# A change to a kernel

A Trainium2 kernel in raw Bass for eight cores. Each change is traced through the code before it is run; then its result is given, and at the end why.

## The inputs

From the reference program:

~~~python
kernel_name = 'mk_hybrid_d1_jaxref_r8_ac3e63'
~~~

The reference program's inputs, by name, type and shape, before any split over the cores:

~~~text
L0_attn_a_x: float32 [16, 512, 128]
L0_attn_a_qkv_w: float32 [128, 384]
L0_attn_a_qkv_b: float32 [384]
L0_attn_a_out_w: float32 [128, 128]
L0_attn_a_out_b: float32 [128]
L0_attn_b_qkv_w: float32 [128, 384]
L0_attn_b_qkv_b: float32 [384]
L0_attn_b_out_w: float32 [128, 128]
L0_attn_b_out_b: float32 [128]
L0_ffn_ln_gamma: float32 [128]
L0_ffn_ln_beta: float32 [128]
L0_ffn_fc1_q: int32 [128, 512]
L0_ffn_fc1_scales: float32 [1, 512]
L0_ffn_fc1_bias: float32 [512]
L0_ffn_fc2_q: int32 [512, 128]
L0_ffn_fc2_scales: float32 [4, 128]
L0_ffn_fc2_bias: float32 [128]
~~~

## The kernel

This version passes the check below.

~~~python
from contextlib import ExitStack
import concourse.bass as bass
from concourse import mybir
from concourse.alu_op_type import AluOpType as ALU
F32 = mybir.dt.float32
BF16 = mybir.dt.bfloat16
I32 = mybir.dt.int32
ACT = mybir.ActivationFunctionType
AX_X = mybir.AxisListType.X
P = 128
CORES = 8
BATCH, TOK, D = 16, 512, 128
SEQS = BATCH // CORES
HEADS, HD = 16, 8
ROT = HD // 2
FF = 512
LAYERS = 2
ITEMS = LAYERS * SEQS
HALVES = 2 * ITEMS
R = TOK // P
HR = R // 2
HT = TOK // 2
FC = FF // P
GROUPS = 4 * HALVES
STEPS = 4 * GROUPS
TERMS = 8
MAX_TERM = TERMS - 1
MAX_PARTS = 4
MAX_ROWS = 4 * MAX_PARTS
VCOLS = 32
VROW = HEADS * VCOLS + VCOLS
SCALE = HD ** -0.5
EPS = 1e-5
PAIRS_SWAPPED = [p ^ ROT for p in range(32)]
VEC_RING, ACT_RING, PBUF = 3, 4, 4
ROPE_ON_VECTOR = (0,)
SUM_ON_VECTOR = (0, 1)
SPLIT_ON_VECTOR = (0, 1)
LOADS = ((0, 2), (2, 4), (4, 8))
PICKED = (0, 2)
PICKS = LOADS[0][1]
WARM_UP = (11, 47)
WARM_STEPS = 11
PART_DMAS = 5
LAG, GAP = 9, 8
MAX_T, O_T = 2.6, 2.85
PV_T = 1.75
V_FIRST = 3.2
BEFORE = {"ln_stat": -1, "ln_in": 1, "x_t": 1.5, "qk": 3.5, "swap": 5.5, "rope": 5.5, "rope_sum": 6.55,
          "split_hi": 9.5, "split_rest": 9.6, "first_parts": 7.7, "split_mid": 10.5, "split_lo": 12.1,
          "other_parts": 12, "stack": 13, "v": 4.5}
BY_ITEM = ("first_parts", "other_parts", "stack")
SECOND_SEQUENCE = (4, 14)
BEHIND = {"x_biased": -6, "attn_t": 2.5, "out": 4, "ln_post": 5.5, "h_t": 8.5, "fc1": 10.5, "fc1_b": 11.5,
          "silu": 11.5, "silu_b": 12.6, "x2_base": 13.5, "fc2": 13.5, "next": 17.5}
SOON = (1, 3)
BEHIND_SOON = {"x_biased": -6, "attn_t": 2, "out": 3, "ln_post": 4, "h_t": 6.5, "fc1": 7.5, "fc1_b": 8.7, "silu": 9.5,
               "silu_b": 10.5, "x2_base": 7, "fc2": 11.5, "next": 12.5}
BEFORE_SOON = {"ln_stat": -0.9, "ln_in": 0.9, "x_t": 3, "qk": 4.2, "swap": 5, "rope": 6.2, "rope_sum": 6.25,
               "split_hi": 9, "split_rest": 9.6, "first_parts": 7.5, "split_mid": 10.6, "split_lo": 11.1,
               "other_parts": 11.5, "stack": 12.5, "v": 10}
def max_step(m):
    return m + (GAP if m >= STEPS // 2 else 0)
def exp_step(e):
    return max_step(e) + LAG
def schedule():
    jobs = []
    def at(time, kind, *index):
        jobs.append((time, len(jobs), (kind,) + index))
    def before(time, kind, u):
        if kind not in BY_ITEM:
            at(time, kind, u)
        elif u % 2:
            at(time, kind, u // 2)
    def gather(time, item):
        for pair in range(PICKS if item in PICKED else 0):
            for side in (1, 0):
                at(time + pair, "pick", item, pair, side)
    at(-50, "warm_up", 0)
    for n, kind in enumerate(BEFORE):
        for u in range(2):
            before(n - 40 if kind != "v" else V_FIRST + u, kind, u)
        if kind == "x_t":
            at(n - 40, "pick_tables")
        if kind == "qk":
            at(n - 40, "warm_up", 1)
    at(-2, "prepare")
    for m in range(WARM_STEPS):
        at(max_step(m) + 0.32, "spin", "before", 2)
    at(max_step(STEPS // 2) + 0.25, "spin", "beside", 10)
    for m in range(STEPS // 2, STEPS // 2 + LAG):
        if max_step(m) > exp_step(STEPS // 2 - 1) + PV_T:
            at(max_step(m) + 0.32, "spin", "between", 2)
    last = exp_step(STEPS - 1)
    for dt in (0, 1):
        at(last + dt, "spin", "beside", 4)
    for dt, n in ((0.05, 4), (BEHIND_SOON["attn_t"] + 0.15, 3), (BEHIND_SOON["ln_post"] + 2.45, 6),
                  (BEHIND_SOON["h_t"] + 0.15, 2), (BEHIND_SOON["silu"] + 0.05, 2), (BEHIND_SOON["silu_b"] + 0.05, 6)):
        at(last + O_T + dt, "spin", "after", n)
    gather(-0.1, 0)
    for m in range(STEPS):
        at(max_step(m) + 0.3, "max", m)
        at(exp_step(m), "exp", m)
        at(exp_step(m | 1) + PV_T, "pv", m)
    for n in range(GROUPS):
        last = 4 * n + 3
        at(max_step(last) + 0.35, "split_max", n)
        at(max_step(last) + MAX_T, "max_t", n)
        if n % 2:
            at(exp_step(last) + PV_T + 0.05, "o_copy", n // 2)
            at(exp_step(last) + O_T, "o_t", n // 2)
    starts = {2 + n: SECOND_SEQUENCE[n] for n in range(2)}
    for u in range(HALVES):
        t = exp_step(16 * u + 15) + O_T
        behind = BEHIND_SOON if u in SOON else BEHIND
        for kind, dt in behind.items():
            if kind in ("fc1", "silu"):
                at(t + dt + 0.1, kind, u, 0)
            elif kind in ("fc1_b", "silu_b"):
                at(t + dt + 0.1, kind[:-2], u, 1)
            elif kind == "fc2" and u == HALVES - 2:
                at(exp_step(STEPS - 1) + O_T + BEHIND["out"] + 0.2, kind, u)
            elif kind != "next":
                at(t + dt + 0.1, kind, u)
        if u + 4 < HALVES:
            starts[u + 4] = t + behind["next"]
        else:
            at(t + BEHIND["next"] + 10, "store", u)
    for u, t in starts.items():
        for kind, dt in (BEFORE_SOON if u - 4 in SOON else BEFORE).items():
            before(t + dt + 0.1, kind, u)
            if kind == "other_parts" and u % 2:
                gather(t + dt + 0.2, u // 2)
    return [job for _, _, job in sorted(jobs)]
JOBS = schedule()
def places(uses):
    return {use: n for n, use in enumerate(use for job in JOBS for use in uses(job))}
VEC = places(lambda job: [job + (0,), job + (1,)] if job[0] == "max" else
             [job] if job[0] in ("v", "o_t", "out", "fc2") or job[0] == "pick" and job[3] == 0 else [])
ACTQ = places(lambda job: [job + (0,), job + (1,)] if job[0] == "exp" else
              [job] if job[0] in ("x_t", "qk", "max_t", "attn_t", "h_t", "fc1") or job[0] == "pick" and job[3] == 1 else [])
def term_slots(side, n):
    return slice(n, MAX_TERM, 3) if side else slice(3 * n, min(3 * n + 3, MAX_TERM))
def half_of(u):
    item, h = divmod(u, 2)
    return item, item % SEQS, item // SEQS, h
def spread(ap, n):
    return ap.unsqueeze(1).broadcast_to([ap.shape[0], n, ap.shape[1]])
def hybrid_layers(nc, x, w_attn, b_qk, b_v, b_out, gamma, beta, fc1_q, fc1_s, fc1_b, fc2_q, fc2_s, fc2_b,
                  cos_t, sin_t, ident_t, max_row_t, out):
    with ExitStack() as ctx:
        def sb(name, shape, dt=F32):
            return ctx.enter_context(nc.sbuf_tensor(name, shape, dt))
        def ps(name, shape, dt=F32):
            return ctx.enter_context(nc.psum_tensor(name, shape, dt))
        def sem(name):
            return ctx.enter_context(nc.semaphore(name))
        qk_dram = nc.dram_tensor("qk_dram", (2, P, TERMS, TOK), BF16, kind="Internal").ap()
        ident = sb("ident", [P, P])
        ident_bf = sb("ident_bf", [P, P], BF16)
        picker = sb("picker", [P, 2, 3, PICKS, P // TERMS, TERMS], BF16)
        max_row = sb("max_row", [P, 1])
        cos_sb = sb("cos_sb", [P, TOK])
        sin_sb = sb("sin_sb", [P, TOK])
        w_sb = sb("w_sb", [P, LAYERS, 4, D])
        qk_bias = sb("qk_bias", [P, LAYERS, 2])
        v_bias = sb("v_bias", [P, LAYERS, D])
        out_bias = sb("out_bias", [P, LAYERS, D])
        gamma_sb = sb("gamma_sb", [P, 1])
        beta_sb = sb("beta_sb", [P, 1])
        q1_int = sb("q1_int", [P, FF], I32)
        q2_int = sb("q2_int", [P, FC, D], I32)
        s1 = sb("s1", [P, FF])
        s2 = sb("s2", [P, FC, D])
        w1 = sb("w1", [P, FF])
        w2 = sb("w2", [P, FC, D])
        fc1_bias = sb("fc1_bias", [P, FC])
        fc2_bias = sb("fc2_bias", [P, D])
        fc2_bias_half = sb("fc2_bias_half", [P, D])
        neg_half = sb("neg_half", [P, HR])
        fill = sb("fill", [P, 2, HT], BF16)
        x_all = sb("x_all", [P, SEQS, R, D])
        stats_in = sb("stats_in", [P, 2, HR, 6])
        mv_in = sb("mv_in", [P, 2, HR, 2])
        var_in = sb("var_in", [P, 2, HR])
        rstd_in = sb("rstd_in", [P, 2, HR])
        xn = sb("xn", [P, 2, HR, D])
        xnT = sb("xnT", [P, 2, TOK])
        lin = sb("lin", [P, 2, 2, HT])
        swapped = sb("swapped", [P, 2, 2, HT])
        rope_a = sb("rope_a", [P, 2, 2, HT])
        rope_b = sb("rope_b", [P, 2, 2, HT])
        rotated = sb("rotated", [P, 2, 2, HT])
        rest = sb("rest", [P, 2, 2, HT])
        parts = sb("parts", [P, 2, 3, TOK], BF16)
        qk_stack = [sb(f"qk_stack{i}", [P, 2, HEADS // 2, TOK], BF16) for i in range(2)]
        q_stack, k_stack = [[stack[:, side] for stack in qk_stack] for side in range(2)]
        v_sb = [sb(f"v_sb{i}", [P, R, VROW]) for i in range(2)]
        neg_max = sb("neg_max", [P, 2, HR, 2, 2])
        max_parts = sb("max_parts", [P, 2, HR, 2, MAX_PARTS, 2], BF16)
        max_rest = sb("max_rest", [P, HR, 2, 2])
        max_rows = sb("max_rows", [MAX_ROWS, 2, HT], BF16)
        probs = sb("probs", [P, PBUF, 2, 2, HT])
        o_sb = sb("o_sb", [P, 2, HT])
        l_inv = sb("l_inv", [P, 2, HR, 8])
        attn = sb("attn", [P, 2, HR, D])
        attnT = sb("attnT", [P, 2, HT])
        x_biased = sb("x_biased", [P, 2, HR, D])
        x1 = sb("x1", [P, 2, HR, D])
        stats_post = sb("stats_post", [P, 2, HR, 6])
        mv_post = sb("mv_post", [P, 2, HR, 2])
        var_post = sb("var_post", [P, 2, 2, HR])
        rstd_post = sb("rstd_post", [P, 2, 2, HR])
        hn = sb("hn", [P, 2, HR, D])
        h0 = sb("h0", [P, HR, D])
        x1_h0 = sb("x1_h0", [P, HR, D])
        x2_base = sb("x2_base", [P, 2, HR, D])
        hT = sb("hT", [P, 2, HT])
        fc1_y = sb("fc1_y", [P, FC, HT])
        fc1_t = sb("fc1_t", [P, FC, HT])
        act_sb = sb("act_sb", [P, 2, FC, HT])
        vec_bank = [ps(f"vec_bank{i}", [P, TOK]) for i in range(VEC_RING)]
        act_bank = [ps(f"act_bank{i}", [P, TOK]) for i in range(ACT_RING)]
        o_bank = ps("o_bank", [P, TOK])
        ident_loaded = sem("ident_loaded")
        x_loaded = [sem(f"x_loaded{i}") for i in range(SEQS)]
        w_loaded = sem("w_loaded")
        tables_loaded = sem("tables_loaded")
        const_loaded = sem("const_loaded")
        picker_cleared = sem("picker_cleared")
        picker_ready = sem("picker_ready")
        v_cleared = sem("v_cleared")
        pool_setup = sem("pool_setup")
        fill_ready = sem("fill_ready")
        fill_written = sem("fill_written")
        ident_bf_ready = sem("ident_bf_ready")
        ffn_weights = sem("ffn_weights")
        vec_filled = sem("vec_filled")
        vec_read = sem("vec_read")
        act_filled = sem("act_filled")
        act_read = sem("act_read")
        ln_in_stat = sem("ln_in_stat")
        ln_in_rstd = sem("ln_in_rstd")
        xn_ready = sem("xn_ready")
        rope_products = [sem(f"rope_products{i}") for i in range(2)]
        swapped_ready = sem("swapped_ready")
        rope_sum = [sem(f"rope_sum{i}") for i in range(2)]
        qk_hi = [sem(f"qk_hi{i}") for i in range(2)]
        qk_split = [sem(f"qk_split{i}") for i in range(2)]
        parts_written = sem("parts_written")
        k_loaded = [sem(f"k_loaded{i}") for i in range(len(LOADS))]
        q_loaded = [sem(f"q_loaded{i}") for i in range(len(LOADS) + 1)]
        max_split = sem("max_split")
        rows_loaded = [sem(f"rows_loaded{i}") for i in range(2)]
        pv_done = sem("pv_done")
        o_copied = sem("o_copied")
        l_inverted = sem("l_inverted")
        x_biased_done = sem("x_biased_done")
        ln_post_stat = sem("ln_post_stat")
        ln_post_rstd = sem("ln_post_rstd")
        hn_ready = sem("hn_ready")
        x2_base_done = sem("x2_base_done")
        tanh_done = sem("tanh_done")
        silu_done = sem("silu_done")
        stored = sem("stored")
        block = ctx.enter_context(nc.Block())
        N_CONST, N_TABLES = 10, 3
        def x_half(seq, h):
            return x_all[:, seq, HR * h:HR * h + HR, :]
        def flat(ap):
            return ap.rearrange("p r d -> p (r d)")
        def x_ready(eng, u):
            _, seq, layer, _ = half_of(u)
            if layer == 0:
                eng.wait_ge(x_loaded[seq], 16)
            else:
                eng.wait_ge(vec_read, VEC["fc2", u - 4] + 1)
        def loads(i, item):
            gathered = i < len(LOADS) and LOADS[i][0] < PICKS
            return sum(not (gathered and n in PICKED) for n in range(item + 1))
        def stack_free(eng, item):
            if item >= 2:
                eng.wait_ge(act_filled, ACTQ["exp", 32 * (item - 1) - 1, 1] + 1)
        def v_heads(i):
            halves = v_sb[i][:, :, :].rearrange("p r (o x) -> p r o x", o=2)[:, :, :, 0:HEADS // 2 * VCOLS]
            return halves.rearrange("p r o (m c) -> p r o m c", c=VCOLS)
        def part(u, n):
            return parts[:, :, n, HT * (u % 2):HT * (u % 2) + HT]
        def rope(eng, u):
            h = u % 2
            cols = slice(HT * h, HT * h + HT)
            if u == 0:
                eng.wait_ge(tables_loaded, 16 * N_TABLES)
            eng.wait_ge(act_read, ACTQ["qk", u] + 1)
            if u >= 2:
                eng.wait_ge(rope_sum[h], u // 2)
            eng.tensor_tensor(rope_a[:, h], lin[:, h], spread(cos_sb[:, cols], 2), ALU.mult).then_inc(rope_products[h], 1)
            eng.wait_ge(swapped_ready, u + 1)
            eng.tensor_tensor(rope_b[:, h], swapped[:, h], spread(sin_sb[:, cols], 2), ALU.mult)\
                .then_inc(rope_products[h], 1)
        def rope_add(eng, u):
            h = u % 2
            eng.wait_ge(rope_products[h], 2 * (u // 2) + 2)
            if u >= 2:
                eng.wait_ge(qk_split[h], 3 * (u // 2))
            eng.tensor_tensor(rotated[:, h], rope_a[:, h], rope_b[:, h], ALU.add).then_inc(rope_sum[h], 1)
        def split_rest(eng, u):
            h = u % 2
            eng.wait_ge(qk_hi[h], u // 2 + 1)
            eng.tensor_tensor(rest[:, h], rotated[:, h], part(u, 0), ALU.subtract).then_inc(qk_split[h], 1)
        def split_lo(eng, u):
            h = u % 2
            eng.wait_ge(qk_split[h], 3 * (u // 2) + 2)
            eng.tensor_tensor(part(u, 2), rest[:, h], part(u, 1), ALU.subtract).then_inc(qk_split[h], 1)
        @block.sync
        def _(sp):
            def query_part_out(n, t, m):
                sp.dma_start(qk_dram[0, :, t:t + m, :], parts[:, 0, n:n + 1].to_broadcast([P, m, TOK]))\
                    .then_inc(parts_written, 16)
            def first_parts_out(item):
                if item:
                    for i, loaded in enumerate(k_loaded):
                        sp.wait_ge(loaded, 16 * loads(i, item - 1))
                    for i, loaded in enumerate(q_loaded):
                        sp.wait_ge(loaded, 16 * loads(i, item - 1))
                for hi in qk_hi:
                    sp.wait_ge(hi, item + 1)
                query_part_out(0, 0, 3)
                sp.dma_start(qk_dram[1, :, 6, :], parts[:, 1, 0]).then_inc(parts_written, 16)
            def other_parts_out(item):
                for split in qk_split:
                    sp.wait_ge(split, 3 * item + 2)
                query_part_out(1, 3, 3)
                for split in qk_split:
                    sp.wait_ge(split, 3 * item + 3)
                sp.dma_start(qk_dram[1, :, 0:6, :].rearrange("p (o n) t -> p o (n t)", o=2),
                             parts[:, 1].rearrange("p n t -> p (n t)").unsqueeze(1).broadcast_to([P, 2, 3 * TOK]))\
                    .then_inc(parts_written, 16)
                query_part_out(2, 6, 1)
            def stack_in(item):
                if item == 0:
                    sp.wait_ge(fill_written, 32)
                stack_free(sp, item)
                sp.wait_ge(parts_written, 16 * PART_DMAS * (item + 1))
                src = qk_dram.rearrange("w (p s d) t n -> (s d t) w p n", s=2, d=HD)
                stack = qk_stack[item % 2]
                low, high = slice(0, HT), slice(HT, TOK)
                picked = PICKS if item in PICKED else 0
                for i, (first, end) in enumerate(LOADS):
                    if first < picked:
                        continue
                    sp.dma_start(stack[:, 1, first:end, :], src[:, 1, first:end, :]).then_inc(k_loaded[i], 16)
                    sp.dma_start(stack[:, 0, first:end, low], src[:, 0, first:end, low]).then_inc(q_loaded[i], 16)
                sp.dma_start(stack[:, 0, picked:, high], src[:, 0, picked:, high]).then_inc(q_loaded[len(LOADS)], 16)
            sp.dma_start(x_all[:, 0].rearrange("p r d -> p (r d)"), x[0]).then_inc(x_loaded[0], 16)
            sp.dma_start(ident[:, :], ident_t).then_inc(ident_loaded, 16)
            sp.dma_start(w_sb[:, 0], w_attn[0]).then_inc(w_loaded, 16)
            sp.dma_start(qk_bias[:, :, :], b_qk.rearrange("l k w -> k l w")).then_inc(w_loaded, 16)
            sp.dma_start(cos_sb[:, :], cos_t).then_inc(tables_loaded, 16)
            sp.dma_start(sin_sb[:, :], sin_t).then_inc(tables_loaded, 16)
            sp.dma_start(max_row[:, :], max_row_t).then_inc(tables_loaded, 16)
            sp.dma_start(v_bias[:, :, :].rearrange("p l n -> p (l n)"), b_v.to_broadcast([P, LAYERS * D]))\
                .then_inc(w_loaded, 16)
            sp.wait_ge(fill_ready, 2)
            for s in range(2):
                sp.dma_start(qk_dram[s, :, MAX_TERM, :].rearrange("p (h n) -> p h n", h=2), spread(fill[:, s, :], 2))\
                    .then_inc(fill_written, 16)
            for seq in range(1, SEQS):
                sp.dma_start(x_all[:, seq].rearrange("p r d -> p (r d)"), x[seq]).then_inc(x_loaded[seq], 16)
            for layer in range(1, LAYERS):
                sp.dma_start(w_sb[:, layer], w_attn[layer]).then_inc(const_loaded, 16)
            for dst, src in (
                (out_bias[:, :, :].rearrange("p l n -> p (l n)"), b_out.to_broadcast([P, LAYERS * D])),
                (q1_int[:, :], fc1_q), (s1[:, :], fc1_s.to_broadcast([P, FF])),
                (q2_int[:, :, :], fc2_q.rearrange("(c p) n -> p c n", p=P)),
                (s2[:, :, :].rearrange("p c n -> p (c n)"), fc2_s.to_broadcast([P, FF])),
                (fc1_bias[:, :], fc1_b), (fc2_bias[:, :], fc2_b.to_broadcast([P, D])),
                (gamma_sb[:, :], gamma), (beta_sb[:, :], beta),
            ):
                sp.dma_start(dst, src).then_inc(const_loaded, 16)
            for job in JOBS:
                kind, u = job[0], job[1] if len(job) > 1 else None
                if kind == "first_parts":
                    first_parts_out(u)
                elif kind == "other_parts":
                    other_parts_out(u)
                elif kind == "stack":
                    stack_in(u)
                elif kind == "store":
                    _, seq, _, h = half_of(u)
                    sp.wait_ge(vec_read, VEC["fc2", u] + 1)
                    sp.dma_start(out[seq, :, HT * h:HT * h + HT], flat(x_half(seq, h))).then_inc(stored, 16)
            sp.wait_ge(stored, 16 * HALVES // LAYERS)
        @block.tensor
        def _(pe):
            def vec_slot(job):
                n = VEC[job]
                if n >= VEC_RING:
                    pe.wait_ge(vec_read, n + 1 - VEC_RING)
                return vec_bank[n % VEC_RING]
            def act_slot(use):
                n = ACTQ[use]
                if n >= ACT_RING:
                    pe.wait_ge(act_read, n + 1 - ACT_RING)
                return act_bank[n % ACT_RING]
            def transpose_half(dst, src):
                for r in range(HR):
                    mm = nc.tensor.transpose(dst[:, r * P:(r + 1) * P], src[:, r, :], ident[:, :])
                return mm
            def score_max(m):
                item, qt, a, g = m // 32, 2 * (m // 16 % 2) + m // 2 % 2, m % 2, m // 4 % 4
                for i, (first, _) in enumerate(LOADS):
                    if m % 32 == 2 * first and not (item in PICKED and first < PICKS):
                        pe.wait_ge(k_loaded[i], 16 * loads(i, item))
                        pe.wait_ge(q_loaded[i], 16 * loads(i, item))
                if m % 32 == 16:
                    pe.wait_ge(q_loaded[len(LOADS)], 16 * (item + 1))
                if item in PICKED and m % 32 < PICKS:
                    pe.wait_ge(act_read, ACTQ["pick", item, m % 32, 1] + 1)
                    pe.wait_ge(vec_read, VEC["pick", item, m % 32, 0] + 1)
                for s in range(2):
                    rows = slice(64 * s, 64 * s + 64)
                    nc.tensor.matmul(vec_slot(("max", m, s))[:, :], q_stack[item % 2][rows, 2 * g + a, qt * P:(qt + 1) * P],
                                     k_stack[item % 2][rows, 2 * g + a, :], start=True, stop=True).then_inc(vec_filled, 1)
            def score_exp(e):
                item, h, g, kc, n = e // 32, e // 16 % 2, e // 4 % 4, e % 4, e // 4
                if kc == 0:
                    pe.wait_ge(rows_loaded[n % 2], 16 * (n // 2 + 1))
                banks = [act_slot(("exp", e, s)) for s in range(2)]
                for a in range(2):
                    for s in range(2):
                        rows = slice(64 * s, 64 * s + 64)
                        mm = nc.tensor.matmul(banks[s][:, a * HT:(a + 1) * HT],
                                              k_stack[item % 2][rows, 2 * g + a, kc * P:(kc + 1) * P],
                                              q_stack[item % 2][rows, 2 * g + a, h * HT:(h + 1) * HT],
                                              start=True, stop=True)
                        if a == 1:
                            mm.then_inc(act_filled, 1)
            def weighted_sum(e):
                item, g, kc, n = e // 32, e // 4 % 4, e % 4, e // 4
                if e % 32 == 0:
                    pe.wait_ge(vec_read, VEC["v", 2 * item + 1] + 1)
                odd = n % 2
                if kc == 0 and not odd and n:
                    pe.wait_ge(o_copied, n // 2)
                pe.wait_ge(act_read, ACTQ["exp", e, 1] + 1)
                for a in range(2):
                    for s in range(2):
                        j = 2 * a + s
                        col = HEADS // 2 * VCOLS * odd + VCOLS * (4 * (g // 2) + j)
                        mm = nc.tensor.matmul(o_bank[32 * j:32 * j + 32, 0:HT], v_sb[item % 2][:, kc, col:col + VCOLS],
                                              probs[:, e % PBUF, s, a, :], start=kc == 0 and not odd,
                                              stop=kc == R - 1 and odd == 1)
                mm.then_inc(pv_done, 1)
            for job in JOBS:
                kind, u = job[0], job[1] if len(job) > 1 else None
                if kind == "warm_up":
                    pe.wait_ge(fill_ready, 2)
                    if u:
                        pe.wait_ge(act_read, ACTQ["qk", 1] + 1)
                    for _ in range(WARM_UP[u]):
                        nc.tensor.matmul(o_bank[:, :], fill[:, 0, 0:P], fill[:, :, :].rearrange("p s n -> p (s n)"),
                                         start=True, stop=True)
                elif kind == "spin":
                    _, place, count = job
                    if place == "between":
                        pe.wait_ge(o_copied, GROUPS // 4)
                    elif place == "after":
                        pe.wait_ge(o_copied, GROUPS // 2)
                    for _ in range(count):
                        if place == "beside":
                            nc.tensor.matmul(o_bank[:, HT:TOK], fill[:, 0, 0:P], fill[:, 0, :], start=False, stop=False,
                                             skip_group_check=True)
                        else:
                            nc.tensor.matmul(o_bank[:, :], fill[:, 0, 0:P], fill[:, :, :].rearrange("p s n -> p (s n)"),
                                             start=True, stop=True)
                elif kind == "pick":
                    _, item, pair, side = job
                    if job == ("pick", PICKED[0], 0, 1):
                        pe.wait_ge(picker_ready, 6)
                    for split in qk_split:
                        pe.wait_ge(split, 3 * (item + 1))
                    bank = act_slot(job) if side else vec_slot(job)
                    for n in range(3):
                        mm = nc.tensor.matmul(bank[:, :], picker[:, side, n, pair].rearrange("p a t -> p (a t)"),
                                              parts[:, side, n, :], start=n == 0, stop=n == 2)
                    mm.then_inc(act_filled if side else vec_filled, 1)
                elif kind == "max":
                    score_max(u)
                elif kind == "exp":
                    score_exp(u)
                elif kind == "pv":
                    weighted_sum(u)
                elif kind == "max_t":
                    if u == 0:
                        pe.wait_ge(ident_bf_ready, 1)
                    pe.wait_ge(max_split, 4 * (u + 1))
                    bank = act_slot(job)[:, 0:HT // 2].bitcast(BF16)
                    for r in range(HR):
                        mm = nc.tensor.transpose(bank[0:MAX_ROWS, r * P:(r + 1) * P],
                                                 max_parts[:, u % 2, r].rearrange("p s n a -> p (s n a)"), ident_bf[:, :])
                    mm.then_inc(act_filled, 1)
                elif kind == "o_t":
                    pe.wait_ge(o_copied, u + 1)
                    bank = vec_slot(job)
                    for r in range(HR):
                        mm = nc.tensor.transpose(bank[:, r * P:(r + 1) * P], o_sb[:, u % 2, r * P:(r + 1) * P],
                                                 ident[:, :])
                    mm.then_inc(vec_filled, 1)
                elif kind == "x_t":
                    if u == 0:
                        pe.wait_ge(ident_loaded, 16)
                    pe.wait_ge(xn_ready, u + 1)
                    transpose_half(act_slot(job), xn[:, u % 2]).then_inc(act_filled, 1)
                elif kind == "qk":
                    item, _, layer, h = half_of(u)
                    if item == 0:
                        pe.wait_ge(w_loaded, 48)
                    elif item == SEQS:
                        pe.wait_ge(const_loaded, 16 * N_CONST)
                    pe.wait_ge(act_read, ACTQ["x_t", u] + 1)
                    bank = act_slot(job)
                    for i in range(2):
                        mm = nc.tensor.matmul(bank[:, i * HT:(i + 1) * HT], w_sb[:, layer, i, :],
                                              xnT[:, item % 2, h * HT:(h + 1) * HT], start=True, stop=True)
                    mm.then_inc(act_filled, 1)
                elif kind == "v":
                    item, _, layer, h = half_of(u)
                    bank = vec_slot(job)
                    for r in range(HR):
                        t = (HR * h + r) * P
                        mm = nc.tensor.matmul(bank[:, r * P:(r + 1) * P], xnT[:, item % 2, t:t + P],
                                              w_sb[:, layer, 2, :], start=True, stop=True)
                    mm.then_inc(vec_filled, 1)
                elif kind == "attn_t":
                    pe.wait_ge(vec_read, VEC["o_t", 2 * u + 1] + 1)
                    transpose_half(act_slot(job), attn[:, u % 2]).then_inc(act_filled, 1)
                elif kind == "out":
                    _, _, layer, _ = half_of(u)
                    pe.wait_ge(act_read, ACTQ["attn_t", u] + 1)
                    bank = vec_slot(job)
                    for r in range(HR):
                        mm = nc.tensor.matmul(bank[:, r * P:(r + 1) * P], attnT[:, u % 2, r * P:(r + 1) * P],
                                              w_sb[:, layer, 3, :], start=True, stop=True)
                    mm.then_inc(vec_filled, 1)
                elif kind == "h_t":
                    pe.wait_ge(hn_ready, u + 1)
                    transpose_half(act_slot(job), hn[:, u % 2]).then_inc(act_filled, 1)
                elif kind == "fc1":
                    if u == 0:
                        pe.wait_ge(ffn_weights, 4)
                    pe.wait_ge(act_read, ACTQ["h_t", u] + 1)
                    bank = act_slot(job)
                    for i in range(2):
                        c = 2 * job[2] + i
                        mm = nc.tensor.matmul(bank[:, i * HT:(i + 1) * HT], w1[:, c * P:(c + 1) * P], hT[:, u % 2, :],
                                              start=True, stop=True)
                    mm.then_inc(act_filled, 1)
                elif kind == "fc2":
                    pe.wait_ge(silu_done, 2 * (u + 1))
                    bank = vec_slot(job)
                    for r in range(HR):
                        for c in range(FC):
                            mm = nc.tensor.matmul(bank[:, r * P:(r + 1) * P], act_sb[:, u % 2, c, r * P:(r + 1) * P],
                                                  w2[:, c, :], start=c == 0, stop=c == FC - 1)
                    mm.then_inc(vec_filled, 1)
        @block.scalar
        def _(act):
            for job in JOBS:
                kind, u = job[0], job[1] if len(job) > 1 else None
                if job in ACTQ:
                    act.wait_ge(act_filled, ACTQ[job] + 1)
                if kind == "exp":
                    if u >= PBUF:
                        act.wait_ge(pv_done, u + 1 - PBUF)
                    for s in range(2):
                        n = ACTQ["exp", u, s]
                        act.wait_ge(act_filled, n + 1)
                        nc.scalar.activation(probs[:, u % PBUF, s].rearrange("p a n -> p (a n)"),
                                             act_bank[n % ACT_RING][:, :], ACT.Exp, scale=SCALE).then_inc(act_read, 1)
                elif kind == "max_t":
                    if u >= 2:
                        act.wait_ge(rows_loaded[u % 2], 16 * (u // 2))
                    bank = act_bank[ACTQ[job] % ACT_RING][:, 0:HT // 2].bitcast(BF16)
                    nc.scalar.copy(max_rows[:, u % 2, :], bank[0:MAX_ROWS, :]).then_inc(act_read, 1)
                    half, g = divmod(u, 4)
                    item, _, _, h = half_of(half)
                    act.wait_ge(act_read, ACTQ[job] + 1)
                    act.dma_start(q_stack[item % 2][MAX_TERM::2 * TERMS, 2 * g:2 * g + 2, HT * h:HT * h + HT],
                                  max_rows[:, u % 2, :]).then_inc(rows_loaded[u % 2], 16)
                elif kind == "o_copy":
                    act.wait_ge(pv_done, 8 * (u + 1))
                    if u >= 2:
                        act.wait_ge(vec_filled, VEC["o_t", u - 2] + 1)
                    nc.scalar.copy(o_sb[:, u % 2, :], o_bank[:, 0:HT]).then_inc(o_copied, 1)
                elif kind == "x_t":
                    item, _, _, h = half_of(u)
                    if u >= 4:
                        act.wait_ge(vec_filled, VEC["v", u - 4] + 1)
                    nc.scalar.copy(xnT[:, item % 2, h * HT:(h + 1) * HT], act_bank[ACTQ[job] % ACT_RING][:, 0:HT])\
                        .then_inc(act_read, 1)
                elif kind == "qk":
                    _, _, layer, _ = half_of(u)
                    if u == 0:
                        act.wait_ge(w_loaded, 48)
                    if u >= 2:
                        act.wait_ge(rope_products[u % 2], 2 * (u // 2))
                    bank = act_bank[ACTQ[job] % ACT_RING]
                    for i in range(2):
                        ev = nc.scalar.activation(lin[:, u % 2, i, :], bank[:, i * HT:(i + 1) * HT], ACT.Identity,
                                                  bias=qk_bias[:, layer, i:i + 1])
                    ev.then_inc(act_read, 1)
                elif kind == "pick" and job[3] == 1:
                    _, item, pair, _ = job
                    if item == PICKED[0]:
                        act.wait_ge(tables_loaded, 16 * N_TABLES)
                    stack_free(act, item)
                    nc.scalar.activation(k_stack[item % 2][:, pair, :], act_bank[ACTQ[job] % ACT_RING][:, :], ACT.Identity,
                                         bias=max_row[:, 0:1]).then_inc(act_read, 1)
                elif kind == "split_hi":
                    if u >= 2 and u // 2 - 1 in PICKED:
                        act.wait_ge(act_filled, ACTQ["pick", u // 2 - 1, PICKS - 1, 1] + 1)
                        act.wait_ge(vec_filled, VEC["pick", u // 2 - 1, PICKS - 1, 0] + 1)
                    if u >= 2:
                        act.wait_ge(parts_written, 16 * PART_DMAS * (u // 2))
                    act.wait_ge(rope_sum[u % 2], u // 2 + 1)
                    nc.scalar.copy(part(u, 0), rotated[:, u % 2]).then_inc(qk_hi[u % 2], 1)
                elif kind == "attn_t":
                    if u >= 2:
                        act.wait_ge(vec_filled, VEC["out", u - 2] + 1)
                    nc.scalar.copy(attnT[:, u % 2, :], act_bank[ACTQ[job] % ACT_RING][:, 0:HT]).then_inc(act_read, 1)
                elif kind == "h_t":
                    if u == 0:
                        act.wait_ge(const_loaded, 16 * N_CONST)
                    if u >= 2:
                        act.wait_ge(act_filled, ACTQ["fc1", u - 2, 1] + 1)
                    nc.scalar.activation(hT[:, u % 2, :], act_bank[ACTQ[job] % ACT_RING][:, 0:HT], ACT.Identity,
                                         bias=beta_sb[:, 0:1], scale=gamma_sb[:, 0:1]).then_inc(act_read, 1)
                elif kind == "fc1":
                    pair = slice(2 * job[2], 2 * job[2] + 2)
                    if u:
                        act.wait_ge(silu_done, 2 * (u - 1) + job[2] + 1)
                    bank = act_bank[ACTQ[job] % ACT_RING]
                    for i in range(2):
                        c = 2 * job[2] + i
                        ev = nc.scalar.activation(fc1_y[:, c, :], bank[:, i * HT:(i + 1) * HT], ACT.Identity,
                                                  bias=fc1_bias[:, c:c + 1])
                    ev.then_inc(act_read, 1)
                    act.wait_ge(act_read, ACTQ[job] + 1)
                    nc.scalar.activation(fc1_t[:, pair, :], fc1_y[:, pair, :], ACT.Tanh, scale=0.5).then_inc(tanh_done, 1)
        @block.vector
        def _(dve):
            nc.vector.memset(fill[:, 0, :], 0.0).then_inc(fill_ready, 1)
            nc.vector.memset(fill[:, 1, :], 1.0).then_inc(fill_ready, 1)
            def ln_stats(stats, mean_var, src, u, stat):
                for r in range(HR):
                    st = nc.vector.bn_stats(stats[:, u % 2, r, :], src[:, r, :])
                st.then_inc(stat, 1)
                dve.wait_ge(stat, 2 * u + 1)
                for r in range(HR):
                    ag = nc.vector.bn_aggr(mean_var[:, u % 2, r, :], stats[:, u % 2, r, :])
                ag.then_inc(stat, 1)
            for job in JOBS:
                kind, u = job[0], job[1] if len(job) > 1 else None
                bank = None
                if job in VEC:
                    dve.wait_ge(vec_filled, VEC[job] + 1)
                    bank = vec_bank[VEC[job] % VEC_RING]
                if kind == "max":
                    n, qt, a = u // 4, u // 2 % 2, u % 2
                    if u % 4 == 0 and n >= 2:
                        dve.wait_ge(max_split, 4 * (n - 1))
                    for s in range(2):
                        place = VEC["max", u, s]
                        dve.wait_ge(vec_filled, place + 1)
                        nc.vector.tensor_reduce(neg_max[:, n % 2, qt, s:s + 1, a], vec_bank[place % VEC_RING][:, :], AX_X,
                                                ALU.max, negate=True).then_inc(vec_read, 1)
                elif kind == "pick" and job[3] == 0:
                    _, item, pair, _ = job
                    stack_free(dve, item)
                    nc.vector.tensor_copy(q_stack[item % 2][:, pair, :], bank[:, :]).then_inc(vec_read, 1)
                elif kind == "pick_tables":
                    dve.wait_ge(ident_loaded, 16)
                    dve.wait_ge(picker_cleared, 1)
                    for side in range(2):
                        for n in range(3):
                            dst = picker[:, side, n, :, :, term_slots(side, n)]
                            nc.vector.tensor_copy(dst, ident[:, 0:PICKS * P // TERMS].rearrange("p (a w) -> p a w", a=PICKS)
                                                  .unsqueeze(3).broadcast_to(list(dst.shape))).then_inc(picker_ready, 1)
                elif kind == "v":
                    item, _, layer, h = half_of(u)
                    if u == 0:
                        dve.wait_ge(v_cleared, 4)
                        dve.wait_ge(w_loaded, 48)
                    if item >= 2:
                        dve.wait_ge(pv_done, 32 * (item - 1))
                    for r in range(HR):
                        ev = nc.vector.tensor_tensor(
                            v_heads(item % 2)[:, HR * h + r, :, :, 0:HD],
                            bank[:, r * P:(r + 1) * P].rearrange("p (o m d) -> p o m d", o=2, d=HD),
                            v_bias[:, layer, :].rearrange("p (o m d) -> p o m d", o=2, d=HD), ALU.add)
                    ev.then_inc(vec_read, 1)
                elif kind == "o_t":
                    half, g = divmod(u, 2)
                    rows = bank[:, 0:HT].rearrange("p (r j c) -> p r j c", r=HR, c=VCOLS // 2)
                    if g == 0 and half >= 2:
                        dve.wait_ge(act_filled, ACTQ["attn_t", half - 2] + 1)
                    nc.vector.reciprocal(l_inv[:, u % 2], rows[:, :, :, HD]).then_inc(l_inverted, 1)
                    dve.wait_ge(l_inverted, u + 1)
                    nc.vector.tensor_tensor(
                        attn[:, half % 2, :, 64 * g:64 * g + 64].rearrange("p r (j d) -> p r j d", d=HD),
                        rows[:, :, :, 0:HD], l_inv[:, u % 2].unsqueeze(3).broadcast_to([P, HR, 8, HD]), ALU.mult)\
                        .then_inc(vec_read, 1)
                elif kind == "out":
                    dve.wait_ge(x_biased_done, u + 1)
                    if u >= 2:
                        dve.wait_ge(x2_base_done, 3 * (u - 1))
                    nc.vector.tensor_tensor(flat(x1[:, u % 2]), bank[:, 0:HT], flat(x_biased[:, u % 2]), ALU.add)\
                        .then_inc(vec_read, 1)
                    dve.wait_ge(vec_read, VEC[job] + 1)
                    ln_stats(stats_post, mv_post, x1[:, u % 2], u, ln_post_stat)
                elif kind == "ln_post":
                    dve.wait_ge(ln_post_rstd, 4 * u + 2)
                    if u >= 2:
                        dve.wait_ge(act_filled, ACTQ["h_t", u - 2] + 1)
                    for r in range(HR):
                        nm = nc.vector.tensor_scalar(hn[:, u % 2, r, :], x1[:, u % 2, r, :], mv_post[:, u % 2, r, 0:1],
                                                     rstd_post[:, u % 2, 1, r:r + 1], ALU.subtract, ALU.mult)
                    nm.then_inc(hn_ready, 1)
                elif kind == "silu":
                    i = job[2]
                    pair = slice(2 * i, 2 * i + 2)
                    dve.wait_ge(tanh_done, 2 * u + i + 1)
                    if i == 0 and u >= 2:
                        dve.wait_ge(vec_filled, VEC["fc2", u - 2] + 1)
                    nc.vector.scalar_tensor_tensor(
                        out=act_sb[:, u % 2, pair, :].rearrange("p c n -> p (c n)"),
                        in0=fc1_t[:, pair, :].rearrange("p c n -> p (c n)"), scalar=1.0,
                        in1=fc1_y[:, pair, :].rearrange("p c n -> p (c n)"),
                        op0=ALU.add, op1=ALU.mult).then_inc(silu_done, 1)
                elif kind == "fc2":
                    _, seq, _, h = half_of(u)
                    dve.wait_ge(x2_base_done, 3 * (u + 1))
                    nc.vector.tensor_tensor(flat(x_half(seq, h)), bank[:, 0:HT], flat(x2_base[:, u % 2]), ALU.add)\
                        .then_inc(vec_read, 1)
                elif kind == "ln_stat":
                    _, seq, _, h = half_of(u)
                    x_ready(dve, u)
                    if u >= 2:
                        dve.wait_ge(xn_ready, u - 1)
                    ln_stats(stats_in, mv_in, x_half(seq, h), u, ln_in_stat)
                elif kind == "ln_in":
                    _, seq, _, h = half_of(u)
                    dve.wait_ge(ln_in_rstd, 2 * (u + 1))
                    if u >= 2:
                        dve.wait_ge(act_filled, ACTQ["x_t", u - 2] + 1)
                    for r in range(HR):
                        nm = nc.vector.tensor_scalar(xn[:, u % 2, r, :], x_all[:, seq, HR * h + r, :],
                                                     mv_in[:, u % 2, r, 0:1], rstd_in[:, u % 2, r:r + 1],
                                                     ALU.subtract, ALU.mult)
                    nm.then_inc(xn_ready, 1)
                elif kind == "swap":
                    h = u % 2
                    dve.wait_ge(act_read, ACTQ["qk", u] + 1)
                    if u >= 2:
                        dve.wait_ge(rope_products[h], 2 * (u // 2))
                    nc.vector.stream_shuffle(swapped[:, h].rearrange("p w t -> p (w t)"),
                                             lin[:, h].rearrange("p w t -> p (w t)"), PAIRS_SWAPPED)\
                        .then_inc(swapped_ready, 1)
                elif kind == "split_mid":
                    h = u % 2
                    dve.wait_ge(qk_split[h], 3 * (u // 2) + 1)
                    nc.vector.tensor_copy(part(u, 1), rest[:, h]).then_inc(qk_split[h], 1)
                elif kind == "rope" and u in ROPE_ON_VECTOR:
                    rope(nc.vector, u)
                elif kind == "rope_sum" and u in SUM_ON_VECTOR:
                    rope_add(nc.vector, u)
                elif kind == "split_rest" and u in SPLIT_ON_VECTOR:
                    split_rest(nc.vector, u)
                elif kind == "split_lo" and u in SPLIT_ON_VECTOR:
                    split_lo(nc.vector, u)
                elif kind == "prepare":
                    dve.wait_ge(ident_loaded, 16)
                    nc.vector.tensor_copy(ident_bf[:, :], ident[:, :]).then_inc(ident_bf_ready, 1)
        @block.gpsimd
        def _(pool):
            nc.gpsimd.memset(neg_half[:, :], -0.5).then_inc(pool_setup, 1)
            nc.gpsimd.memset(picker[:, :, :, :, :, :], 0.0).then_inc(picker_cleared, 1)
            for i in range(2):
                nc.gpsimd.memset(max_parts[:, i, :, :, MAX_PARTS - 1, :], 0.0).then_inc(pool_setup, 1)
            pool.wait_ge(pool_setup, 3)
            def clear_v():
                for i in range(2):
                    nc.gpsimd.memset(v_sb[i][:, :, :], 0.0).then_inc(v_cleared, 1)
                pool.wait_ge(v_cleared, 2)
                for i in range(2):
                    for o in range(2):
                        ones = nc.gpsimd.memset(v_heads(i)[:, :, o, :, HD:HD + 1], 1.0)
                    ones.then_inc(v_cleared, 1)
            for job in JOBS:
                kind, u = job[0], job[1] if len(job) > 1 else None
                if kind == "ln_stat":
                    pool.wait_ge(ln_in_stat, 2 * (u + 1))
                    if u >= 2:
                        pool.wait_ge(xn_ready, u - 1)
                    nc.gpsimd.tensor_scalar(var_in[:, u % 2], mv_in[:, u % 2, :, 1], EPS, None, ALU.add)\
                        .then_inc(ln_in_rstd, 1)
                    pool.wait_ge(ln_in_rstd, 2 * u + 1)
                    nc.gpsimd.tensor_tensor(rstd_in[:, u % 2], var_in[:, u % 2], neg_half[:, :], ALU.pow)\
                        .then_inc(ln_in_rstd, 1)
                    if u == 1:
                        clear_v()
                elif kind == "rope" and u not in ROPE_ON_VECTOR:
                    rope(nc.gpsimd, u)
                elif kind == "rope_sum" and u not in SUM_ON_VECTOR:
                    rope_add(nc.gpsimd, u)
                elif kind == "split_rest" and u not in SPLIT_ON_VECTOR:
                    split_rest(nc.gpsimd, u)
                elif kind == "split_lo" and u not in SPLIT_ON_VECTOR:
                    split_lo(nc.gpsimd, u)
                elif kind == "prepare":
                    pool.wait_ge(const_loaded, 16 * N_CONST)
                    nc.gpsimd.tensor_scalar(w1[:, :], q1_int[:, :], -128.0, None, ALU.add).then_inc(ffn_weights, 1)
                    nc.gpsimd.tensor_scalar(w2[:, :, :], q2_int[:, :, :], -128.0, 0.25, ALU.add, ALU.mult)\
                        .then_inc(ffn_weights, 1)
                    nc.gpsimd.tensor_scalar(fc2_bias_half[:, :], fc2_bias[:, :], 0.5, None, ALU.mult)
                    pool.wait_ge(ffn_weights, 2)
                    nc.gpsimd.tensor_tensor(w1[:, :], w1[:, :], s1[:, :], ALU.mult).then_inc(ffn_weights, 1)
                    nc.gpsimd.tensor_tensor(w2[:, :, :], w2[:, :, :], s2[:, :, :], ALU.mult).then_inc(ffn_weights, 1)
                elif kind == "split_max":
                    n = 4 * u
                    part, whole = max_parts[:, u % 2], neg_max[:, u % 2]
                    pool.wait_ge(vec_read, VEC["max", n + 3, 1] + 1)
                    if u >= 2:
                        pool.wait_ge(act_filled, ACTQ["max_t", u - 2] + 1)
                    nc.gpsimd.tensor_copy(part[:, :, :, 0, :], whole).then_inc(max_split, 1)
                    pool.wait_ge(max_split, n + 1)
                    nc.gpsimd.tensor_tensor(max_rest[:, :, :, :], whole, part[:, :, :, 0, :], ALU.subtract)\
                        .then_inc(max_split, 1)
                    pool.wait_ge(max_split, n + 2)
                    nc.gpsimd.tensor_copy(part[:, :, :, 1, :], max_rest[:, :, :, :]).then_inc(max_split, 1)
                    pool.wait_ge(max_split, n + 3)
                    nc.gpsimd.tensor_tensor(part[:, :, :, 2, :], max_rest[:, :, :, :], part[:, :, :, 1, :],
                                            ALU.subtract).then_inc(max_split, 1)
                elif kind == "x_biased":
                    _, seq, layer, h = half_of(u)
                    if u == 0:
                        pool.wait_ge(const_loaded, 16 * N_CONST)
                    x_ready(pool, u)
                    if u >= 2:
                        pool.wait_ge(vec_read, VEC["out", u - 2] + 1)
                    nc.gpsimd.tensor_tensor(x_biased[:, u % 2], x_half(seq, h), spread(out_bias[:, layer, :], HR), ALU.add)\
                        .then_inc(x_biased_done, 1)
                elif kind == "ln_post":
                    var, terms = mv_post[:, u % 2, :, 1], var_post[:, u % 2]
                    pool.wait_ge(ln_post_stat, 2 * (u + 1))
                    nc.gpsimd.tensor_scalar(terms[:, 1], var, 1.0 + EPS, EPS * EPS, ALU.mult, ALU.add)\
                        .then_inc(ln_post_rstd, 1)
                    pool.wait_ge(ln_post_rstd, 4 * u + 1)
                    nc.gpsimd.tensor_tensor(rstd_post[:, u % 2, 1], terms[:, 1], neg_half[:, :], ALU.pow)\
                        .then_inc(ln_post_rstd, 1)
                    nc.gpsimd.tensor_scalar(terms[:, 0], var, EPS, None, ALU.add).then_inc(ln_post_rstd, 1)
                    pool.wait_ge(ln_post_rstd, 4 * u + 3)
                    nc.gpsimd.tensor_tensor(rstd_post[:, u % 2, 0], terms[:, 0], neg_half[:, :], ALU.pow)\
                        .then_inc(ln_post_rstd, 1)
                elif kind == "x2_base":
                    if u == 0:
                        pool.wait_ge(ffn_weights, 4)
                    pool.wait_ge(ln_post_rstd, 4 * (u + 1))
                    for r in range(HR):
                        nm = nc.gpsimd.tensor_scalar(h0[:, r, :], x1[:, u % 2, r, :], mv_post[:, u % 2, r, 0:1],
                                                     rstd_post[:, u % 2, 0, r:r + 1], ALU.subtract, ALU.mult)
                    nm.then_inc(x2_base_done, 1)
                    pool.wait_ge(x2_base_done, 3 * u + 1)
                    nc.gpsimd.tensor_tensor(x1_h0[:, :, :], x1[:, u % 2], h0[:, :, :], ALU.add).then_inc(x2_base_done, 1)
                    pool.wait_ge(x2_base_done, 3 * u + 2)
                    if u >= 2:
                        pool.wait_ge(vec_read, VEC["fc2", u - 2] + 1)
                    nc.gpsimd.tensor_tensor(x2_base[:, u % 2], x1_h0[:, :, :], spread(fc2_bias_half[:, :], HR), ALU.add)\
                        .then_inc(x2_base_done, 1)
def kernel(**inputs):
    import numpy as np
    from concourse import bacc
    from concourse.bass_utils import run_bass_kernel_spmd
    a = {n: np.asarray(v) for n, v in inputs.items()}
    cols = (np.arange(HEADS)[:, None] * HD + np.concatenate([np.arange(i, HD, 2) for i in range(2)])[None]).ravel()
    heads = np.arange(HEADS).reshape(2, 2, 4)
    v_cols = (heads.transpose(1, 0, 2).reshape(HEADS, 1) * HD + np.arange(HD)[None]).ravel()
    o_rows = (heads.transpose(0, 2, 1).reshape(HEADS, 1) * HD + np.arange(HD)[None]).ravel()
    w_attn, b_qk, b_v, b_out = [], [], [], []
    for n in ("L0_attn_a", "L0_attn_b"):
        w, wo, b = a[f"{n}_qkv_w"], a[f"{n}_out_w"], a[f"{n}_qkv_b"]
        q, k, v = w[:, 0:D], w[:, D:2 * D], w[:, 2 * D:3 * D]
        w_attn.append(np.stack([q[:, cols], k[:, cols], v[:, v_cols], wo[o_rows]], axis=1))
        b_qk.append(np.stack([b[0:D][cols], b[D:2 * D][cols]], axis=1))
        b_v.append(b[2 * D:3 * D][v_cols])
        b_out.append(a[f"{n}_out_b"])
    freqs = (np.float32(10000.0) ** (np.arange(0, HD, 2.0, dtype=np.float32) / HD)).astype(np.float32)
    angles = np.arange(TOK, dtype=np.float32)[:, None] * freqs[None, :]
    order = (np.arange(P)[None, :] * R + np.arange(R)[:, None]).ravel()
    cos, sin = np.cos(angles)[order].T, np.sin(angles)[order].T
    cos_t = np.tile(np.concatenate([cos, cos]), (HEADS, 1)).astype(np.float32)
    sin_t = np.tile(np.concatenate([-sin, sin]), (HEADS, 1)).astype(np.float32)
    x = a["L0_attn_a_x"].reshape(CORES, SEQS, P, R * D)
    shared = {
        "w_attn": np.stack(w_attn), "b_qk": np.stack(b_qk), "b_v": np.concatenate(b_v)[None], "b_out": np.concatenate(b_out)[None],
        "gamma": a["L0_ffn_ln_gamma"].reshape(D, 1), "beta": a["L0_ffn_ln_beta"].reshape(D, 1),
        "fc1_q": a["L0_ffn_fc1_q"], "fc1_s": a["L0_ffn_fc1_scales"].reshape(1, FF),
        "fc1_b": a["L0_ffn_fc1_bias"].reshape(FC, P).T,
        "fc2_q": a["L0_ffn_fc2_q"], "fc2_s": a["L0_ffn_fc2_scales"].reshape(1, FC * D),
        "fc2_b": a["L0_ffn_fc2_bias"].reshape(1, D),
        "cos_t": cos_t, "sin_t": sin_t, "ident_t": np.eye(P, dtype=np.float32),
        "max_row_t": (np.arange(P) % TERMS == MAX_TERM).astype(np.float32)[:, None],
    }
    shared = {f"in_{n}": np.ascontiguousarray(v) for n, v in shared.items()}
    maps = [{"in_x": np.ascontiguousarray(x[core]), **shared} for core in range(CORES)]
    nc = bacc.Bacc("TRN2", target_bir_lowering=False, num_devices=1)
    args = [nc.dram_tensor(n, v.shape, mybir.dt.from_np(v.dtype), kind="ExternalInput").ap() for n, v in maps[0].items()]
    args.append(nc.dram_tensor("out_0", (SEQS, P, R * D), F32, kind="ExternalOutput").ap())
    nc.disable_value_cache = True
    hybrid_layers(nc, *args)
    r = run_bass_kernel_spmd(nc, maps, core_ids=list(range(CORES)))
    return np.concatenate([res["out_0"] for res in r.results]).reshape(BATCH, TOK, D)
~~~

## The check

Each version is built for the chip and then run in the instruction-level simulator with its race detector on. The run must end, and the outputs must be finite and agree with the reference within bounds. A version can fail by a data race, a semaphore race, a deadlock, NaN or inf, wrong values, a read of memory that it has not written, or a refusal by the build. The simulator fills memory that was never written with NaN and refuses most reads of bytes that still belong to an earlier tile.

## Change 1, to the kernel above

~~~diff
--- before.py
+++ after.py
@@ -42,8 +42,8 @@
 WARM_UP = (11, 47)
 WARM_STEPS = 11
 PART_DMAS = 5
-LAG, GAP = 9, 8
-MAX_T, O_T = 2.6, 2.85
+LAG, GAP = 8, 7
+MAX_T, O_T = 1.6, 2.85
 PV_T = 1.75
 V_FIRST = 3.2
 BEFORE = {"ln_stat": -1, "ln_in": 1, "x_t": 1.5, "qk": 3.5, "swap": 5.5, "rope": 5.5, "rope_sum": 6.55,
~~~

### Trace

1. Hunk, line by line.
- `LAG, GAP = 9, 8` becomes `8, 7`. `LAG` enters `exp_step` and the "between" spin range. `GAP` enters `max_step` for m >= 64. Through `JOBS` this reorders `VEC`/`ACTQ` places, hence `vec_bank`, `act_bank` and `o_bank` use and the counts waited on.
- `MAX_T` 2.6 becomes 1.6, so `max_t` comes one step earlier. No shape, buffer or semaphore is added.

2. Base numbers: STEPS = 128, GROUPS = 32, HALVES = 8. Max m runs at m+0.3 (m < 64) or m+7.3. Exp e runs at e+8 or e+15. All engines walk the same `JOBS`, so a deadlock needs a wait on something produced by a later job. Each schedule-dependent edge is checked for that.

3. Does `max_t` still follow its producer? `split_max` n is at 4n+3.35, `max_t` at 4n+4.6, first exp of the group at 4n+8. For n=0: 3.35, 4.6, 8. For n=15: 63.35, 64.6, 68. For n=16: 74.35, 75.6, 79. PE waits `max_split, 4 * (u + 1)` and exp waits `rows_loaded[n % 2], 16 * (n // 2 + 1)`. Both producers are earlier jobs. The reuse wait in `split_max` names `max_t` u-2, at 4u-3.4, also earlier.

4. Can the earlier rows DMA overwrite q rows that score matmuls still read? The DMA follows the `max_t` copy, which follows `split_max`, which waits `vec_read, VEC["max", n + 3, 1] + 1`; DVE has then consumed all four maxes of that group. The DMA touches only entries 2g, 2g+1 and columns of half h, which belong to that group. Data edges order it whatever the step.

5. Spins write all of `o_bank` with `start=True`; does one now fall inside an accumulation? "before" runs for m = 0..10, the last at 10.32. The first pv (e=0,1) is at exp_step(1)+1.75 = 10.75. The margin fell from 1.43 to 0.43, but the order holds and TensorE matmuls complete in program order, as the Trainium skill's TensorE page states.

6. "between": m in 64..71 with m+7 > 72.75, giving m = 66..71 at 73.32..78.32. pv 62 and 63 are at 72.75 and the copy of u=7 at 72.8. The spin waits `o_copied, GROUPS // 4` = 8, which that copy supplies from an earlier job. pv 64 follows at 72+8+1.75 = 81.75. No partial sum is lost.

7. "beside" writes columns HT:TOK at 71.25, between pv 61 (70.75) and pv 62 (72.75), with `start=False`, so no bits are cleared. Could ScalarE be reading the same bank then? Copy u=6 was waited on by pv 56 (`o_copied, n // 2` = 7), issued at 66.75; copy u=7 waits for pv 63. No collision arises. The tail "beside" spins are at last+0 and last+1 and its copy at last+1.8: same relative order as before.

8. Layer 1 production against its max. u=0: t = 25.85, so start[4] = 43.35; fc2 u=0 at 39.45 precedes `ln_stat` u=4 at 42.45. u=1: t = 41.85, fc2 at 53.45, start[5] = 54.35, `ln_stat` u=5 at 53.55. `split_lo` u=5 is at 65.55, picks at 66.05 and 67.05, stack at 66.95, max 64 at 71.3. `stack_free` needs exp 31, at 39.

9. Item 3: u=3 has t = 73.85, start[7] = 86.35, stack at 98.95, max 96 at 103.3. Its `stack_free` needs exp 63 at 71. `first_parts` item 3 at 93.95 follows stack 2.

10. v reuse: u=4 at 47.95 needs `pv_done` 32 (pv 31 at 40.75); u=6 at 79.95 needs 64 (72.75). Both are earlier. Consumer side: pv 64 at 81.75 follows v u=5 at 64.45; pv 96 at 113.75 follows v u=7 at 96.45.

11. Picker and parts reuse: `split_hi` u=6 at 84.95 waits on item 2's picks at 67.05. Item 1 work is fixed at starts 4 and 14: stack at 27.1 against max 32 at 32.3, v u=3 at 18.6 against pv 32 at 42.75. Tail chains hang on exp and shift together; fc2 u=6 falls at last+7.05, after its `x2_base` at last+0.45.

12. Ring reuse: `vec_slot` waits n+1-3 reads and `act_slot` n+1-4, with places recomputed from the new order, so every bank wait names an earlier consumer. probs reuse: exp e waits for pv e-4, e.g. exp 4 at 12 after pv 0 at 10.75.

13. Weighing: no wait points forward, and every reuse stays closed by a recomputed count. The riskiest spot is the last "before" spin at 10.32 against pv at 10.75, closed by PE program order; next is "between", closed by `pe.wait_ge(o_copied, GROUPS // 4)`. The forecast is a pass.

Verdict before the run: it passes the check (chance of passing: 94 in 100).

### Result

The version passed the check.

## Why change 1 passed

A near version failed with a data race:

~~~text
PsumBankConflict: PSUM bank conflict (core 0): Activation READ(o_bank) and the earlier PE WRITE(o_bank) both use PSUM bank 7, partitions 0-31, and nothing orders them: the earlier instruction is PE instruction #890 and engine Activation is only synchronized with PE instructions through #880.
Prior Instruction I-1572 :  PE Matmult out=[dt.float32@o_bank_set+256:[[512, 128], [1, 256]]] in=[dt.bfloat16@fill_set:[[512, 128], [1, 256]], dt.bfloat16@fill_set:[[512, 128], [1, 128]]] start_tensor_calc=False stop_tensor_calc=False tile_size=(128, 128) tile_position=(0, 0) 
[cut]
~~~

From that version to this one:

~~~diff
--- before.py
+++ after.py
@@ -43,5 +43,5 @@
 WARM_STEPS = 11
 PART_DMAS = 5
-LAG, GAP = 8, 9
+LAG, GAP = 8, 7
 MAX_T, O_T = 1.6, 2.85
 PV_T = 1.75
~~~

The weakest place is the ten-matmul spin `at(max_step(STEPS // 2) + 0.25, "spin", "beside", 10)`. It writes `o_bank[:, HT:TOK]` and, unlike "between" and "after", has no `o_copied` wait; only its place in `JOBS` protects it. The rule, from the Trainium skill's PSUM page, is that two engines may not access one bank × quadrant at once, even at disjoint columns.

Here GAP is 7, so the spin sits at 71.25. pv 62 and 63 follow on PE at 72.75, and the copy of u=7 (72.8) waits `pv_done, 8 * (u + 1)` = 64, which pv 63 supplies. Matmuls complete in program order, so that wait covers the spin. The copy of u=6 is finished too: pv 56 waited for `o_copied` 7.

With GAP 9 the spin moves to 73.25, behind pv 63 and the copy's place. Nothing then orders it against `nc.scalar.copy(o_sb[:, u % 2, :], o_bank[:, 0:HT])`. The message fits: PE #890 writes `o_bank_set+256` with both calc flags False, while Activation is synchronized only through #880, ten instructions earlier. The copy is likely u=7; the message prints no Activation id. The order of places alone decides it, and a GAP of 8 would give 72.25, still before 72.75 (not run).

On a chip. No chip run of this version is shown, and a pass in the simulator leaves that open.

The trace in hindsight. Step 7 decided it: spin at 71.25, pv 62 at 72.75, and "copy u=7 waits for pv 63".

Three statements are false. Step 5's "Spins write all of `o_bank` with `start=True`" does not hold for the "beside" spins, which step 7 describes correctly. Step 3's "at 4u-3.4" holds only while `max_t` u-2 lies in the first half; for u=18 it is at 75.6, not 68.6, still before `split_max` 18 at 82.35. Step 13's "every reuse stays closed by a recomputed count" fails for the "beside" spin, which has no wait and is kept by its place before pv 62. Step 13 also names the "before" spin as riskiest, whereas the near version broke at "beside".

The pass settles the 0.43 margin of step 5 in this check. No step rested on left-out lines.

To carry over. When schedule constants such as `LAG` and `GAP` change, recompute the place of every PE write that carries no wait of its own against the last matmul covered by the other engine's wait on the same PSUM bank. Disjoint columns do not make the two accesses safe.
